# A change to a kernel

A Trainium2 kernel in raw Bass. Each change is traced through the code before it is run; then its result is given, and at the end why.

## The inputs

From the reference program:

~~~python
kernel_name = 'mk_conv_seq_d1_conv_nchw512_5f3a53'
_drawn_inputs = setup_inputs
def setup_inputs(seed: int = 0):
    np.random.seed(seed)
    _w = jnp.asarray
    def _rec_inputs():
        import jax
        import jax.numpy as jnp
        _gk = jax.random.key(seed)
        x = 7.22e-05 + 1 * jax.random.normal(jax.random.fold_in(_gk, 1), (16, 512, 32, 32), jnp.float32)
        return x
    x = _rec_inputs()
    def _L0_conv_setup():
        import jax, jax.numpy as jnp
        import numpy as np
        import math
        GROUPS = 32
        EPS = 1e-05
        NUM_HEADS = 8
        def group_norm(x, gamma, beta):
            B, C, T = x.shape
            xg = x.reshape(B, GROUPS, C // GROUPS, T)
            mean = xg.mean(axis=(2, 3), keepdims=True)
            var = xg.var(axis=(2, 3), keepdims=True)
            xn = (xg - mean) * jax.lax.rsqrt(var + EPS)
            return xn.reshape(B, C, T) * gamma[None, :, None] + beta[None, :, None]
        def qkv_attention(qkv, num_heads):
            B, C3, T = qkv.shape
            split = C3 // (3 * num_heads)
            q, k, v = jnp.split(qkv, 3, axis=1)
            scale = 1.0 / math.sqrt(math.sqrt(split))
            q = (q * scale).reshape(B * num_heads, split, T)
            k = (k * scale).reshape(B * num_heads, split, T)
            v = v.reshape(B * num_heads, split, T)
            w = jnp.einsum('bct,bcs->bts', q, k)
            w = jax.nn.softmax(w.astype(jnp.float32), axis=-1).astype(w.dtype)
            out = jnp.einsum('bts,bcs->bct', w, v)
            return out.reshape(B, -1, T)
        key = jax.random.key(seed)
        ks = jax.random.split(key, 6)
        B, C, H, W = (16, 512, 32, 32)
        x = jax.random.normal(ks[0], (B, C, H, W), dtype=jnp.float32)
        gamma = jnp.ones((C,), jnp.float32)
        beta = jnp.zeros((C,), jnp.float32)
        w_qkv = jax.random.normal(ks[1], (3 * C, C), jnp.float32) * (1.0 / math.sqrt(C))
        b_qkv = jax.random.normal(ks[2], (3 * C,), jnp.float32) * 0.01
        w_proj = jax.random.normal(ks[3], (C, C), jnp.float32) * (1.0 / math.sqrt(C))
        b_proj = jax.random.normal(ks[4], (C,), jnp.float32) * 0.01
        return {'x': x, 'gamma': gamma, 'beta': beta, 'w_qkv': w_qkv, 'b_qkv': b_qkv, 'w_proj': w_proj, 'b_proj': b_proj}
    _L0_conv_all = _L0_conv_setup()
    _L0_conv_in = {k: v for k, v in _L0_conv_all.items() if k in ('gamma', 'beta', 'w_qkv', 'b_qkv', 'w_proj', 'b_proj', )}
    del _L0_conv_all
    return {
        "x": x,
        "L0_conv_gamma": _L0_conv_in["gamma"],
        "L0_conv_beta": _L0_conv_in["beta"],
        "L0_conv_w_qkv": _L0_conv_in["w_qkv"],
        "L0_conv_b_qkv": _L0_conv_in["b_qkv"],
        "L0_conv_w_proj": _L0_conv_in["w_proj"],
        "L0_conv_b_proj": _L0_conv_in["b_proj"],
    }
def setup_inputs(seed=0):
    import zlib
    import numpy as np
    out = dict(_drawn_inputs(seed))
    spreads = {'L0_conv_gamma': (1.0, 0.2), 'L0_conv_beta': (0.0, 0.1)}
    factors = {'L0_conv_b_qkv': 5.983, 'L0_conv_b_proj': 6.11}
    for name, (base, spread) in spreads.items():
        noise = np.random.default_rng([zlib.crc32(name.encode()), seed]).standard_normal(out[name].shape)
        drawn = base * np.exp(spread * noise) if base else spread * noise
        out[name] = jnp.asarray(drawn.astype(out[name].dtype))
    for name, factor in factors.items():
        out[name] = (out[name] * factor).astype(out[name].dtype)
    return out
~~~

## The kernel

This version passes the check below. Parts that the changes do not touch are left out, as marked.

~~~python
import concourse.bass as bass
from concourse import mybir
from contextlib import ExitStack
B, C, T = 16, 512, 1024
HEADS, D, GROUPS, EPS = 8, 64, 32, 1e-5
P = 128
CT = C // P
PAIRS = HEADS // 2
HALF = T // 2
KT = T // P
STEPS = 2 * KT
QUARTER = HALF // 2
RING = 4
NORM_STEPS = (5, 7, 9, 11)
WS = 16.0
MS = 2048.0
def attention_block_kernel(nc, x, gamma, beta, w_qkv_t, b_qkv, w_proj_t, b_proj, out):
    f32, f16 = mybir.dt.float32, mybir.dt.float16
    ALU = mybir.AluOpType
    ACT = mybir.ActivationFunctionType
    AX = mybir.AxisListType
    x_v = x.rearrange("b (c p) t -> b p c t", p=P)
# ... lines 23 to 26 left out
    with ctx:
        def sb(name, shape, dt):
            return ctx.enter_context(nc.sbuf_tensor(name, shape, dt))
        def pb(name, shape, dt):
            return ctx.enter_context(nc.psum_tensor(name, shape, dt))
        def sem(name):
            return ctx.enter_context(nc.semaphore(name))
        wq_h = sb("wq_h", [P, CT, 3 * C], f16)
        wq_l = sb("wq_l", [P, CT, 3 * C], f16)
        wp_h = sb("wp_h", [P, CT, C], f16)
        wp_l = sb("wp_l", [P, CT, C], f16)
        x_sb = sb("x_sb", [P, CT, T], f32)
# ... lines 39 to 56 left out
        inv_all = sb("inv_all", [P, 2, HALF], f32)
        att32 = sb("att32", [P, 2, HALF], f32)
        ah = sb("ah", [P, PAIRS, T], f16)
        al = sb("al", [P, PAIRS, T], f16)
# ... lines 61 to 65 left out
        group_avg = sb("group_avg", [P, P], f32)
        bq16 = sb("bq16", [P, 3 * CT], f32)
        bias_raw = sb("bias_raw", [P, 3 * CT], f32)
        bproj = sb("bproj", [P, CT], f32)
        gam = sb("gam", [P, CT], f32)
        bet = sb("bet", [P, CT], f32)
        minus_half = sb("minus_half", [P, CT], f32)
        stats = sb("stats", [P, CT, 2, 6], f32)
# ... lines 74 to 82 left out
        gn_shift = sb("gn_shift", [P, CT], f32)
        resid_shift = sb("resid_shift", [P, CT], f32)
        slots = pb("slots", [P, 2, 2, HALF], f32)
        side = pb("side", [P, 2, HALF], f32)
        acc = pb("acc", [P, HALF], f32)
        sums = pb("sums", [P, HALF], f32)
        w_loaded = [sem(f"w_loaded{i}") for i in range(2)]
        small_loaded = sem("small_loaded")
        x_loaded = [sem(f"x_loaded{c}") for c in range(CT)]
        w_split_h = sem("w_split_h")
        w_split_l = sem("w_split_l")
        consts_ready = sem("consts_ready")
        rows_ready = sem("rows_ready")
        bias_ready = sem("bias_ready")
        stats_done = sem("stats_done")
        aggr_done = sem("aggr_done")
        gmean_summed = sem("gmean_summed")
        gmean_copied = sem("gmean_copied")
# ... lines 101 to 103 left out
        gvar_summed = sem("gvar_summed")
        var_eps_done = sem("var_eps_done")
        affine = sem("affine")
        xh_done = sem("xh_done")
        xn_done = sem("xn_done")
        xl_done = sem("xl_done")
        resid_done = sem("resid_done")
# ... lines 111 to 128 left out
        half_read = sem("half_read")
        inv_done = sem("inv_done")
        inv_spread = [sem(f"inv_spread{u}") for u in range(2)]
        att_scaled = sem("att_scaled")
        att_biased = sem("att_biased")
        att_hi = sem("att_hi")
        att_lo = sem("att_lo")
        proj_summed = sem("proj_summed")
# ... lines 137 to 139 left out
        STACKED = 12 * 16
        SPREAD = 8 * 16
        def raw_w(c):
            flat = resid[:, 2 * (c % 2):2 * (c % 2) + 2, :].rearrange("p a t -> p (a t)")
            return flat[:, 0:3 * C], flat[:, 3 * C:4 * C]
        def two_banks(t):
            return t.rearrange("p a t -> p (a t)")
        @block.sync
        def _(sp):
            sp.dma_start(bias_raw[:, :], b_qkv).then_inc(small_loaded, 16)
            sp.dma_start(bproj[:, :], b_proj).then_inc(small_loaded, 16)
            sp.dma_start(gam[:, :], gamma).then_inc(small_loaded, 16)
            sp.dma_start(bet[:, :], beta).then_inc(small_loaded, 16)
            for c in range(CT):
                sp.dma_start(x_sb[:, c, :], x_v[0, :, c, :]).then_inc(x_loaded[c], 16)
            for c in range(CT):
                if c >= 2:
                    sp.wait_ge(w_split_l, 2 * (c - 1))
                sp.dma_start(raw_w(c)[0], wqkv_v[:, c, :]).then_inc(w_loaded[c % 2], 16)
                sp.dma_start(raw_w(c)[1], wproj_v[:, c, :]).then_inc(w_loaded[c % 2], 16)
            def stack_pair(g, par):
                sp.wait_ge(qk_lo, 2 * g + 2)
# ... lines 162 to 185 left out
            def turn(b, before, after, p, first, last):
                g = b * PAIRS + p
                stack_max(g, p % 2)
                if not (first and p == 0):
                    spread_inverses(g - 1)
                if p == 0 and not first:
                    store_out(before)
                if not (last and p == PAIRS - 1):
                    if not (first and p == 0):
                        sp.wait_ge(scored, STEPS * g)
                    stack_pair(g + 1, (p + 1) % 2)
                if p == 1 and not last:
                    for c in range(CT):
                        sp.wait_ge(resid_done, CT * b + c + 1)
                        sp.dma_start(x_sb[:, c, :], x_v[after, :, c, :]).then_inc(x_loaded[c], 16)
# ... lines 201 to 214 left out
        def _(pool):
# ... lines 216 to 223 left out
            nc.gpsimd.affine_select(out=ga, in_=ga, compare_op=ALU.is_ge, fill=0.0,
                                    base=0, pattern=[[-n, P // n], [0, n]], channel_multiplier=1).then_inc(consts_ready, 1)
            pool.wait_ge(consts_ready, 4)
            nc.gpsimd.affine_select(out=ga, in_=ga, compare_op=ALU.is_ge, fill=0.0,
                                    base=n - 1, pattern=[[n, P // n], [0, n]], channel_multiplier=-1).then_inc(consts_ready, 1)
            nc.gpsimd.memset(minus_half[:, :], -0.5).then_inc(consts_ready, 1)
            pool.wait_ge(small_loaded, 64)
            pool.wait_ge(consts_ready, 6)
            def group_norm(nb):
                tt = nc.gpsimd.tensor_tensor
                if not isinstance(nb, int) or nb > 0:
                    pool.wait_ge(xl_done, CT * nb)
                pool.wait_ge(var_eps_done, nb + 1)
                tt(rstd[:, :], var_eps[:, :], minus_half[:, :], ALU.pow).then_inc(affine, 1)
                pool.wait_ge(affine, 5 * nb + 1)
                tt(gn_scale[:, :], rstd[:, :], gam[:, :], ALU.mult).then_inc(affine, 1)
                pool.wait_ge(affine, 5 * nb + 2)
                tt(mean_sc[:, :], gmean[:, :], gn_scale[:, :], ALU.mult).then_inc(affine, 1)
                pool.wait_ge(affine, 5 * nb + 3)
                tt(gn_shift[:, :], bet[:, :], mean_sc[:, :], ALU.subtract).then_inc(affine, 1)
                pool.wait_ge(affine, 5 * nb + 4)
                tt(resid_shift[:, :], gn_shift[:, :], bproj[:, :], ALU.add).then_inc(affine, 1)
                def full(c):
                    nc.gpsimd.tensor_scalar(xn32[:, c % 2, :], x_sb[:, c, :], gn_scale[:, c:c + 1], gn_shift[:, c:c + 1],
                                            ALU.mult, ALU.add).then_inc(xn_done, 1)
                def low(c):
                    pool.wait_ge(xh_done, CT * nb + c + 1)
                    pool.wait_ge(xn_done, CT * nb + c + 1)
                    if c:
                        pool.wait_ge(xl_done, CT * nb + c)
                    tt(xl[:, c, :], xn32[:, c % 2, :], xh[:, c, :], ALU.subtract).then_inc(xl_done, 1)
                full(0)
                full(1)
                low(0)
                for c in range(1, CT):
                    low(c)
                    if c + 1 < CT:
                        full(c + 1)
            def finish_pair(g, p):
                tt = nc.gpsimd.tensor_tensor
                for u in range(2):
                    pool.wait_ge(inv_spread[u], SPREAD * (g + 1))
                    tt(att32[:, u, :], att32[:, u, :], inv_all[:, u, :], ALU.mult).then_inc(att_scaled, 1)
                for u in range(2):
                    pool.wait_ge(att_hi, 2 * g + u + 1)
                    tt(al[:, p, u * HALF:(u + 1) * HALF], att32[:, u, :], ah[:, p, u * HALF:(u + 1) * HALF],
                       ALU.subtract).then_inc(att_lo, 1)
            def turn(b, p, first, last):
                if not (first and p == 0):
                    finish_pair(b * PAIRS + p - 1, (p - 1) % PAIRS)
                if p == 2 and not last:
                    group_norm(b + 1)
            group_norm(0)
            for p in range(PAIRS):
                turn(0, p, True, False)
            with pool.Fori(1, B - 1) as b:
# ... lines 280 to 285 left out
        def _(act):
            def normalise(nb, c):
                if c == 0:
                    act.wait_ge(affine, 5 * (nb + 1))
                    act.wait_ge(qk_summed, 2 * PAIRS * nb)
                nc.scalar.activation(xh[:, c, :], x_sb[:, c, :], ACT.Identity, bias=gn_shift[:, c:c + 1],
                                     scale=gn_scale[:, c:c + 1]).then_inc(xh_done, 1)
            def make_residual(b, c):
                nc.scalar.activation(resid[:, c, :], x_sb[:, c, :], ACT.Identity, bias=resid_shift[:, c:c + 1],
                                     scale=gn_scale[:, c:c + 1]).then_inc(resid_done, 1)
            def qk_high(g, i, p, first=False):
                if i == 0 and not first:
                    act.wait_ge(stacked, STACKED * g)
                    act.wait_ge(max_tile, STEPS * g)
                act.wait_ge(qk_summed, 2 * g + i + 1)
                src = slots[:, 0, :, :] if i == 0 else side[:, :, :]
                nc.scalar.activation(nat_h[:, i, :], two_banks(src), ACT.Identity,
                                     bias=bq16[:, i * CT + p:i * CT + p + 1]).then_inc(qk_hi, 1)
# ... lines 304 to 307 left out
            def numerators(g, s):
                n = g * STEPS + s
                act.wait_ge(scored, n + 1)
                if s >= 2:
                    act.wait_ge(pl_done, n - 1)
                nc.scalar.activation(p32[:, s % 2, :, :], slots[:, s % 2, :, :], ACT.Exp,
                                     scale=1.0 / MS).then_inc(exp_done, 1)
                act.wait_ge(exp_done, n + 1)
                if s >= RING:
                    act.wait_ge(pv_done, n - RING + 1)
                nc.scalar.activation(ph[:, s % RING, :, :], p32[:, s % 2, :, :], ACT.Copy).then_inc(ph_done, 1)
            def read_half(g, u, first=False):
                act.wait_ge(pv_done, g * STEPS + (u + 1) * KT)
                if not first:
                    act.wait_ge(att_lo, 2 * g)
                nc.scalar.activation(att32[:, u, :], acc[:, :], ACT.Copy)
                nc.scalar.activation(sums_sb[:, u, :], sums[:, 0:QUARTER], ACT.Copy).then_inc(half_read, 1)
            def finish_pair(g, p):
                for u in range(2):
                    act.wait_ge(att_scaled, 2 * g + u + 1)
                    nc.scalar.activation(att32[:, u, :], att32[:, u, :], ACT.Identity,
                                         bias=bq16[:, 2 * CT + p:2 * CT + p + 1]).then_inc(att_biased, 1)
                    act.wait_ge(att_biased, 2 * g + u + 1)
                    nc.scalar.activation(ah[:, p, u * HALF:(u + 1) * HALF], att32[:, u, :], ACT.Copy).then_inc(att_hi, 1)
            def turn(b, p, first, last):
                g = b * PAIRS + p
                has_next = not (last and p == PAIRS - 1)
                if has_next:
                    qk_high(g + 1, 0, (p + 1) % PAIRS)
                if not (first and p == 0):
                    read_half(g - 1, 1, first=first and p == 1)
                if p == 0:
                    v_high(b)
                    if not first:
                        finish_pair(g - 1, PAIRS - 1)
                if p == 1:
                    if not first:
                        act.wait_ge(out_ready, CT * b)
                    for c in range(CT):
                        make_residual(b, c)
                numerators(g, 0)
                numerators(g, 1)
                if has_next:
                    qk_high(g + 1, 1, (p + 1) % PAIRS)
                if p == 1:
                    act.wait_ge(proj_summed, CT * b)
                if p > 0:
                    finish_pair(g - 1, p - 1)
                for s in range(2, STEPS):
                    numerators(g, s)
                    if s == KT + 1:
# ... lines 359 to 369 left out
            qk_high(0, 1, 0)
            act.wait_ge(w_split_l, 2 * CT)
            for p in range(PAIRS):
                turn(0, p, True, False)
# ... lines 374 to 376 left out
            for p in range(PAIRS):
                turn(B - 1, p, False, True)
            read_half(B * PAIRS - 1, 1)
            finish_pair(B * PAIRS - 1, PAIRS - 1)
        @block.vector
        def _(dve):
            nc.vector.memset(ones[:, :], 1.0).then_inc(rows_ready, 1)
            nc.vector.memset(k_main[D:D + 1, :, :, :], MS).then_inc(rows_ready, 1)
            dve.wait_ge(small_loaded, 64)
            nc.vector.tensor_scalar(bq16[:, :], bias_raw[:, :], WS, None, ALU.mult).then_inc(bias_ready, 1)
            def gn_stats(nb):
                for c in range(CT):
                    dve.wait_ge(x_loaded[c], 16 * (nb + 1))
                    for a in range(2):
                        nc.vector.bn_stats(stats[:, c, a, :], x_sb[:, c, a * HALF:(a + 1) * HALF]).then_inc(stats_done, 1)
            def gn_aggregate():
                for c in range(CT):
                    nc.vector.bn_aggr(mv[:, c, :], stats[:, c, :, :].rearrange("p a s -> p (a s)")).then_inc(aggr_done, 1)
            def gn_center(nb):
                dve.wait_ge(gmean_summed, nb + 1)
                nc.vector.tensor_copy(gmean[:, :], acc[:, 0:CT]).then_inc(gmean_copied, 1)
                dve.wait_ge(gmean_copied, nb + 1)
                nc.vector.tensor_tensor(dev[:, :], mv[:, :, 0], gmean[:, :], ALU.subtract).then_inc(dev_done, 1)
                dve.wait_ge(dev_done, nb + 1)
                nc.vector.tensor_tensor(dev2[:, :], dev[:, :], dev[:, :], ALU.mult).then_inc(dev2_done, 1)
                dve.wait_ge(dev2_done, nb + 1)
                nc.vector.tensor_tensor(chan_var[:, :], dev2[:, :], mv[:, :, 1], ALU.add).then_inc(chan_var_done, 1)
            def gn_var(nb):
                dve.wait_ge(gvar_summed, nb + 1)
                nc.vector.tensor_scalar(var_eps[:, :], acc[:, 0:CT], EPS, None, ALU.add).then_inc(var_eps_done, 1)
            def qk_low(g, i, p):
                dve.wait_ge(qk_hi, 2 * g + i + 1)
                src = slots[:, 0, :, :] if i == 0 else side[:, :, :]
                nc.vector.scalar_tensor_tensor(
                    out=nat_l[:, i, :], in0=two_banks(src), scalar=bq16[:, i * CT + p:i * CT + p + 1],
                    in1=nat_h[:, i, :], op0=ALU.add, op1=ALU.subtract).then_inc(qk_lo, 1)
            def v_low(b):
                for j in range(KT // 2):
                    dve.wait_ge(v_hi, 4 * b + j + 1)
                    nc.vector.tensor_tensor(vl[:, 2 * j:2 * j + 2, :], slots[:, j % 2, :, :], vh[:, 2 * j:2 * j + 2, :],
                                            ALU.subtract).then_inc(v_lo, 1)
            def max_reduce(g, m):
                dve.wait_ge(max_tile, g * STEPS + m + 1)
                nc.vector.tensor_reduce(max_part[:, m // 2, m % 2, :], side[:, :, :], axis=AX.X,
                                        op=ALU.max).then_inc(max_reduced, 1)
            def max_finish(g, first=False):
                dve.wait_ge(max_reduced, (g + 1) * STEPS)
                nc.vector.tensor_tensor(max_all[:, :, :].rearrange("p h n -> p n h"), max_part[:, :, 0, :],
                                        max_part[:, :, 1, :], ALU.max).then_inc(max_combined, 1)
                dve.wait_ge(max_turned, g + 1)
                if not first:
                    dve.wait_ge(max_stacked, 32 * g)
                nc.vector.tensor_scalar(max_row[:, :], side[0:2 * KT, 0, 0:P], -1.0 / MS, None,
                                        ALU.mult).then_inc(max_scaled, 1)
            def low_numerators(g, s):
                n = g * STEPS + s
                dve.wait_ge(ph_done, n + 1)
                if s >= RING:
                    dve.wait_ge(pv_done, n - RING + 1)
                nc.vector.tensor_tensor(pl[:, s % RING, :, :], p32[:, s % 2, :, :], ph[:, s % RING, :, :],
                                        ALU.subtract).then_inc(pl_done, 1)
            def invert(g, u, first=False):
                dve.wait_ge(half_read, 2 * g + u + 1)
                if not first:
                    dve.wait_ge(inv_spread[u], SPREAD * g)
                nc.vector.reciprocal(inv_sum[:, u, :], sums_sb[:, u, :]).then_inc(inv_done, 1)
            def project(b, first=False):
                for j in range(CT):
                    dve.wait_ge(proj_summed, CT * b + j + 1)
                    if j >= 2 or not first:
                        dve.wait_ge(out_stored[j % 2], 16 * (CT // 2 * b + j // 2))
                    if j == 0:
                        dve.wait_ge(resid_done, CT * (b + 1))
                    nc.vector.scalar_tensor_tensor(
                        out=stage[:, j % 2, :], in0=two_banks(slots[:, j % 2, :, :]),
                        scalar=1.0 / (WS * WS), in1=resid[:, j, :], op0=ALU.mult, op1=ALU.add).then_inc(out_ready, 1)
            def turn(b, p, first, last):
                g = b * PAIRS + p
                has_next = not (last and p == PAIRS - 1)
                start = first and p == 0
                max_reduce(g, STEPS - 2)
                max_reduce(g, STEPS - 1)
                max_finish(g, first=start)
                if has_next:
                    qk_low(g + 1, 0, (p + 1) % PAIRS)
                if not start:
                    invert(g - 1, 0, first=first and p == 1)
                    invert(g - 1, 1, first=first and p == 1)
                if p == 0:
                    v_low(b)
                    if not first:
                        project(b - 1, first=isinstance(b, int) and b == 1)
                if p == 2 and not last:
                    gn_stats(b + 1)
                low_numerators(g, 0)
                if p == 2 and not last:
                    dve.wait_ge(stats_done, 2 * CT * (b + 2))
                low_numerators(g, 1)
                if p == 2 and not last:
                    gn_aggregate()
                if has_next:
                    qk_low(g + 1, 1, (p + 1) % PAIRS)
                if p == 2 and not last:
                    gn_center(b + 1)
                for s in range(2, STEPS):
                    if has_next:
                        max_reduce(g + 1, s - 2)
                    if p == 2 and not last and s == 2:
                        gn_var(b + 1)
                    low_numerators(g, s)
            gn_stats(0)
            dve.wait_ge(stats_done, 2 * CT)
            gn_aggregate()
            gn_center(0)
            gn_var(0)
            dve.wait_ge(bias_ready, 1)
            for c in range(CT):
                dve.wait_ge(w_split_h, 2 * c + 2)
                nc.vector.scalar_tensor_tensor(out=wq_l[:, c, :], in0=raw_w(c)[0], scalar=WS, in1=wq_h[:, c, :],
                                               op0=ALU.mult, op1=ALU.subtract).then_inc(w_split_l, 1)
                nc.vector.scalar_tensor_tensor(out=wp_l[:, c, :], in0=raw_w(c)[1], scalar=WS, in1=wp_h[:, c, :],
                                               op0=ALU.mult, op1=ALU.subtract).then_inc(w_split_l, 1)
            qk_low(0, 0, 0)
            qk_low(0, 1, 0)
            for m in range(STEPS - 2):
                max_reduce(0, m)
# ... lines 503 to 513 left out
        def _(pe):
            mm = nc.tensor.matmul
            pe.wait_ge(consts_ready, 6)
            pe.wait_ge(rows_ready, 2)
            def gn_group_mean(nb):
                pe.wait_ge(aggr_done, CT * (nb + 1))
                mm(acc[:, 0:CT], group_avg[:, :], mv[:, :, 0], start=True, stop=True).then_inc(gmean_summed, 1)
            def gn_group_var(nb):
                pe.wait_ge(chan_var_done, nb + 1)
                mm(acc[:, 0:CT], group_avg[:, :], chan_var[:, :], start=True, stop=True).then_inc(gvar_summed, 1)
            def three(bank, parts):
                last = None
                terms = [(w[i], m[j]) for w, m in parts for i, j in ((0, 0), (0, 1), (1, 0))]
                for t, (w, m) in enumerate(terms):
                    last = mm(bank, w, m, start=t == 0, stop=t == len(terms) - 1)
                return last
            def qk_project(i, a, p):
                cols = slice(i * C + p * P, i * C + (p + 1) * P)
                half = slice(a * HALF, (a + 1) * HALF)
                bank = slots[:, 0, a, :] if i == 0 else side[:, a, :]
                last = three(bank, [((wq_h[:, c, cols], wq_l[:, c, cols]), (xh[:, c, half], xl[:, c, half]))
                                    for c in range(CT)])
                if a == 1:
                    last.then_inc(qk_summed, 1)
            def v_project(b, free):
# ... lines 539 to 549 left out
            def max_pass(g, m):
                if m == 0:
                    pe.wait_ge(qk_lo, 2 * g + 2)
                else:
                    pe.wait_ge(max_reduced, g * STEPS + m)
                q0, k0 = (m // 2) * P, (m % 2) * HALF
                for h in range(2):
                    last = mm(side[:, h, :], nat_h[h * D:(h + 1) * D, 0, q0:q0 + P],
                              nat_h[h * D:(h + 1) * D, 1, k0:k0 + HALF], start=True, stop=True)
                last.then_inc(max_tile, 1)
            def max_turn(g):
                pe.wait_ge(max_combined, g + 1)
                nc.tensor.transpose(side[0:2 * KT, 0, 0:P], max_all[:, :, :].rearrange("p h n -> p (h n)"),
                                    ident[:, :]).then_inc(max_turned, 1)
            def score(g, par, s):
                if s >= 2:
                    pe.wait_ge(exp_done, g * STEPS + s - 1)
                u, st = s // KT, s % KT
                keys, queries = slice(st * P, (st + 1) * P), slice(u * HALF, (u + 1) * HALF)
                for h in range(2):
                    mm(slots[:, s % 2, h, :], k_cross[:, par, h, keys], q_cross[:, par, h, queries], start=True, stop=False)
                    last = mm(slots[:, s % 2, h, :], k_main[:, par, h, keys], q_main[:, par, h, queries], start=False, stop=True)
                last.then_inc(scored, 1)
            def weigh(g, p, s):
                u, st = s // KT, s % KT
                pe.wait_ge(pl_done, g * STEPS + s + 1)
                for i, (v, m) in enumerate(((vh, ph), (vl, ph), (vh, pl))):
                    for h in range(2):
                        c0 = p * P + h * D
                        mm(acc[h * D:(h + 1) * D, :], v[:, st, c0:c0 + D], m[:, s % RING, h, :],
                           start=st == 0 and i == 0, stop=st == KT - 1 and i == 2)
            def add_up(s):
                st = s % KT
                for i, m in enumerate((ph, pl)):
                    for h in range(2):
                        for q in range(2):
                            row = 32 * (2 * h + q)
                            last = mm(sums[row:row + 32, 0:QUARTER], ones[:, 0:32],
                                      m[:, s % RING, h, q * QUARTER:(q + 1) * QUARTER],
                                      start=st == 0 and i == 0, stop=st == KT - 1 and i == 1)
                last.then_inc(pv_done, 1)
            def project(b, free):
                for j in range(CT):
                    if j == 0:
                        pe.wait_ge(att_lo, 2 * PAIRS * (b + 1))
                    if j < 2:
                        free(j)
                    else:
                        pe.wait_ge(out_ready, CT * b + j - 1)
                    cols = slice(j * P, (j + 1) * P)
                    for a in range(2):
                        half = slice(a * HALF, (a + 1) * HALF)
                        last = three(slots[:, j % 2, a, :], [((wp_h[:, c, cols], wp_l[:, c, cols]),
                                                              (ah[:, c, half], al[:, c, half])) for c in range(PAIRS)])
                    last.then_inc(proj_summed, 1)
            def end_pair(g, p):
                for s in (STEPS - 2, STEPS - 1):
                    weigh(g, p, s)
                for s in (STEPS - 2, STEPS - 1):
                    add_up(s)
            def turn(b, p, first, last):
                g = b * PAIRS + p
                has_next = not (last and p == PAIRS - 1)
                start = first and p == 0
                max_pass(g, STEPS - 2)
                if has_next:
                    if p == PAIRS - 1:
                        pe.wait_ge(xl_done, CT * (b + 2))
                    if not start:
                        pe.wait_ge(exp_done, STEPS * g - 1)
                    qk_project(0, 0, (p + 1) % PAIRS)
                max_pass(g, STEPS - 1)
                if has_next:
                    qk_project(0, 1, (p + 1) % PAIRS)
                max_turn(g)
                if not start:
                    end_pair(g - 1, (p - 1) % PAIRS)
                if p == 0:
                    def slot_for_v(j):
                        if j == 0:
                            pe.wait_ge(qk_lo, 2 * (g + 1) + 1)
                        elif not start:
                            pe.wait_ge(exp_done, STEPS * g)
                    v_project(b, slot_for_v)
                if has_next:
# ... lines 635 to 644 left out
                elif has_next:
                    pe.wait_ge(qk_lo, 2 * (g + 1) + 1)
                    pe.wait_ge(exp_done, STEPS * g)
                else:
                    pe.wait_ge(exp_done, STEPS * g)
                score(g, p % 2, 0)
                score(g, p % 2, 1)
                if has_next:
                    qk_project(1, 1, (p + 1) % PAIRS)
                if p == 2 and not last:
                    pe.wait_ge(half_read, 2 * g)
                    gn_group_mean(b + 1)
                for s in range(2, STEPS, 2):
                    score(g, p % 2, s)
                    score(g, p % 2, s + 1)
                    if has_next:
                        max_pass(g + 1, s - 2)
                    if p == 2 and not last and s == 2:
                        gn_group_var(b + 1)
                        pe.wait_ge(var_eps_done, b + 2)
                    if s == 2 and not start:
                        pe.wait_ge(half_read, 2 * g)
                    if s == KT + 2:
                        pe.wait_ge(half_read, 2 * g + 1)
                    weigh(g, p, s - 2)
                    weigh(g, p, s - 1)
                    if has_next:
                        max_pass(g + 1, s - 1)
                    add_up(s - 2)
                    add_up(s - 1)
            gn_group_mean(0)
            gn_group_var(0)
            pe.wait_ge(w_split_l, 2 * CT)
            pe.wait_ge(xl_done, CT)
            pe.wait_ge(var_eps_done, 1)
            for i in range(2):
                for a in range(2):
                    qk_project(i, a, 0)
            for m in range(STEPS - 2):
                max_pass(0, m)
            pe.wait_ge(qk_lo, 2)
            for p in range(PAIRS):
                turn(0, p, True, False)
            with pe.Fori(1, B - 1) as b:
                for p in range(PAIRS):
                    turn(b, p, False, False)
            for p in range(PAIRS):
                turn(B - 1, p, False, True)
            g_end = B * PAIRS
            end_pair(g_end - 1, PAIRS - 1)
            project(B - 1, lambda j: pe.wait_ge(exp_done, STEPS * g_end - 1 + j))
def kernel(**inputs):
    import numpy as _np
# ... lines 698 to 712 left out
    for name, a in laid_out.items():
        a = _np.ascontiguousarray(a)
        arrays[name] = a
        args.append(nc.dram_tensor(name, a.shape, _mybir.dt.from_np(a.dtype), kind="ExternalInput").ap())
    y = nc.dram_tensor("y", (B, C, T), _mybir.dt.float32, kind="ExternalOutput").ap()
# ... lines 718 to 721 left out
~~~

## The check

Each version is built for the chip and then run in the instruction-level simulator with its race detector on. The run must end, and the outputs must be finite and agree with the reference within bounds. A version can fail by a data race, a semaphore race, a deadlock, NaN or inf, wrong values, a read of memory that it has not written, or a refusal by the build. The simulator fills memory that was never written with NaN and refuses most reads of bytes that still belong to an earlier tile.

## Change 1, to the kernel above

~~~diff
--- before.py
+++ after.py
@@ -66,6 +66,9 @@
         group_avg = sb("group_avg", [P, P], f32)
         bq16 = sb("bq16", [P, 3 * CT], f32)
         bias_raw = sb("bias_raw", [P, 3 * CT], f32)
+        bv_h = sb("bv_h", [P, CT], f16)
+        bv_l = sb("bv_l", [P, CT], f16)
+        bproj_raw = sb("bproj_raw", [P, CT], f32)
         bproj = sb("bproj", [P, CT], f32)
         gam = sb("gam", [P, CT], f32)
         bet = sb("bet", [P, CT], f32)
@@ -94,6 +97,9 @@
         consts_ready = sem("consts_ready")
         rows_ready = sem("rows_ready")
         bias_ready = sem("bias_ready")
+        bv_split = sem("bv_split")
+        bv_summed = sem("bv_summed")
+        bproj_ready = sem("bproj_ready")
         stats_done = sem("stats_done")
         aggr_done = sem("aggr_done")
         gmean_summed = sem("gmean_summed")
@@ -104,6 +110,7 @@
         gvar_summed = sem("gvar_summed")
         var_eps_done = sem("var_eps_done")
         affine = sem("affine")
+        resid_shifted = sem("resid_shifted")
         xh_done = sem("xh_done")
         xn_done = sem("xn_done")
         xl_done = sem("xl_done")
@@ -130,7 +137,6 @@
         inv_done = sem("inv_done")
         inv_spread = [sem(f"inv_spread{u}") for u in range(2)]
         att_scaled = sem("att_scaled")
-        att_biased = sem("att_biased")
         att_hi = sem("att_hi")
         att_lo = sem("att_lo")
         proj_summed = sem("proj_summed")
@@ -147,7 +153,7 @@
         @block.sync
         def _(sp):
             sp.dma_start(bias_raw[:, :], b_qkv).then_inc(small_loaded, 16)
-            sp.dma_start(bproj[:, :], b_proj).then_inc(small_loaded, 16)
+            sp.dma_start(bproj_raw[:, :], b_proj).then_inc(small_loaded, 16)
             sp.dma_start(gam[:, :], gamma).then_inc(small_loaded, 16)
             sp.dma_start(bet[:, :], beta).then_inc(small_loaded, 16)
             for c in range(CT):
@@ -229,20 +235,18 @@
             nc.gpsimd.memset(minus_half[:, :], -0.5).then_inc(consts_ready, 1)
             pool.wait_ge(small_loaded, 64)
             pool.wait_ge(consts_ready, 6)
-            def group_norm(nb):
+            def group_norm(nb, first=False):
                 tt = nc.gpsimd.tensor_tensor
-                if not isinstance(nb, int) or nb > 0:
+                if not first:
                     pool.wait_ge(xl_done, CT * nb)
                 pool.wait_ge(var_eps_done, nb + 1)
                 tt(rstd[:, :], var_eps[:, :], minus_half[:, :], ALU.pow).then_inc(affine, 1)
-                pool.wait_ge(affine, 5 * nb + 1)
+                pool.wait_ge(affine, 4 * nb + 1)
                 tt(gn_scale[:, :], rstd[:, :], gam[:, :], ALU.mult).then_inc(affine, 1)
-                pool.wait_ge(affine, 5 * nb + 2)
+                pool.wait_ge(affine, 4 * nb + 2)
                 tt(mean_sc[:, :], gmean[:, :], gn_scale[:, :], ALU.mult).then_inc(affine, 1)
-                pool.wait_ge(affine, 5 * nb + 3)
+                pool.wait_ge(affine, 4 * nb + 3)
                 tt(gn_shift[:, :], bet[:, :], mean_sc[:, :], ALU.subtract).then_inc(affine, 1)
-                pool.wait_ge(affine, 5 * nb + 4)
-                tt(resid_shift[:, :], gn_shift[:, :], bproj[:, :], ALU.add).then_inc(affine, 1)
                 def full(c):
                     nc.gpsimd.tensor_scalar(xn32[:, c % 2, :], x_sb[:, c, :], gn_scale[:, c:c + 1], gn_shift[:, c:c + 1],
                                             ALU.mult, ALU.add).then_inc(xn_done, 1)
@@ -252,6 +256,11 @@
                     if c:
                         pool.wait_ge(xl_done, CT * nb + c)
                     tt(xl[:, c, :], xn32[:, c % 2, :], xh[:, c, :], ALU.subtract).then_inc(xl_done, 1)
+                def shift_residual():
+                    tt(resid_shift[:, :], gn_shift[:, :], bproj[:, :], ALU.add).then_inc(resid_shifted, 1)
+                pool.wait_ge(affine, 4 * nb + 4)
+                if not first:
+                    shift_residual()
                 full(0)
                 full(1)
                 low(0)
@@ -259,21 +268,29 @@
                     low(c)
                     if c + 1 < CT:
                         full(c + 1)
+                if first:
+                    pool.wait_ge(bproj_ready, 1)
+                    shift_residual()
             def finish_pair(g, p):
                 tt = nc.gpsimd.tensor_tensor
+                halves = [slice(u * HALF, (u + 1) * HALF) for u in range(2)]
                 for u in range(2):
                     pool.wait_ge(inv_spread[u], SPREAD * (g + 1))
+                    tt(ah[:, p, halves[u]], att32[:, u, :], inv_all[:, u, :], ALU.mult).then_inc(att_hi, 1)
+                for u in range(2):
+                    pool.wait_ge(att_hi, 2 * g + u + 1)
                     tt(att32[:, u, :], att32[:, u, :], inv_all[:, u, :], ALU.mult).then_inc(att_scaled, 1)
                 for u in range(2):
-                    pool.wait_ge(att_hi, 2 * g + u + 1)
-                    tt(al[:, p, u * HALF:(u + 1) * HALF], att32[:, u, :], ah[:, p, u * HALF:(u + 1) * HALF],
-                       ALU.subtract).then_inc(att_lo, 1)
+                    pool.wait_ge(att_scaled, 2 * g + u + 1)
+                    tt(al[:, p, halves[u]], att32[:, u, :], ah[:, p, halves[u]], ALU.subtract).then_inc(att_lo, 1)
             def turn(b, p, first, last):
+                if p == 1 and not first:
+                    pool.wait_ge(proj_summed, CT * b)
                 if not (first and p == 0):
                     finish_pair(b * PAIRS + p - 1, (p - 1) % PAIRS)
                 if p == 2 and not last:
                     group_norm(b + 1)
-            group_norm(0)
+            group_norm(0, first=True)
             for p in range(PAIRS):
                 turn(0, p, True, False)
             with pool.Fori(1, B - 1) as b:
@@ -286,7 +303,7 @@
         def _(act):
             def normalise(nb, c):
                 if c == 0:
-                    act.wait_ge(affine, 5 * (nb + 1))
+                    act.wait_ge(affine, 4 * (nb + 1))
                     act.wait_ge(qk_summed, 2 * PAIRS * nb)
                 nc.scalar.activation(xh[:, c, :], x_sb[:, c, :], ACT.Identity, bias=gn_shift[:, c:c + 1],
                                      scale=gn_scale[:, c:c + 1]).then_inc(xh_done, 1)
@@ -322,37 +339,25 @@
                     act.wait_ge(att_lo, 2 * g)
                 nc.scalar.activation(att32[:, u, :], acc[:, :], ACT.Copy)
                 nc.scalar.activation(sums_sb[:, u, :], sums[:, 0:QUARTER], ACT.Copy).then_inc(half_read, 1)
-            def finish_pair(g, p):
-                for u in range(2):
-                    act.wait_ge(att_scaled, 2 * g + u + 1)
-                    nc.scalar.activation(att32[:, u, :], att32[:, u, :], ACT.Identity,
-                                         bias=bq16[:, 2 * CT + p:2 * CT + p + 1]).then_inc(att_biased, 1)
-                    act.wait_ge(att_biased, 2 * g + u + 1)
-                    nc.scalar.activation(ah[:, p, u * HALF:(u + 1) * HALF], att32[:, u, :], ACT.Copy).then_inc(att_hi, 1)
             def turn(b, p, first, last):
                 g = b * PAIRS + p
                 has_next = not (last and p == PAIRS - 1)
+                if not (first and p == 0):
+                    read_half(g - 1, 1, first=first and p == 1)
                 if has_next:
                     qk_high(g + 1, 0, (p + 1) % PAIRS)
-                if not (first and p == 0):
-                    read_half(g - 1, 1, first=first and p == 1)
                 if p == 0:
                     v_high(b)
-                    if not first:
-                        finish_pair(g - 1, PAIRS - 1)
                 if p == 1:
                     if not first:
                         act.wait_ge(out_ready, CT * b)
+                    act.wait_ge(resid_shifted, b + 1)
                     for c in range(CT):
                         make_residual(b, c)
                 numerators(g, 0)
                 numerators(g, 1)
                 if has_next:
                     qk_high(g + 1, 1, (p + 1) % PAIRS)
-                if p == 1:
-                    act.wait_ge(proj_summed, CT * b)
-                if p > 0:
-                    finish_pair(g - 1, p - 1)
                 for s in range(2, STEPS):
                     numerators(g, s)
                     if s == KT + 1:
@@ -377,18 +382,20 @@
             for p in range(PAIRS):
                 turn(B - 1, p, False, True)
             read_half(B * PAIRS - 1, 1)
-            finish_pair(B * PAIRS - 1, PAIRS - 1)
         @block.vector
         def _(dve):
             nc.vector.memset(ones[:, :], 1.0).then_inc(rows_ready, 1)
             nc.vector.memset(k_main[D:D + 1, :, :, :], MS).then_inc(rows_ready, 1)
             dve.wait_ge(small_loaded, 64)
             nc.vector.tensor_scalar(bq16[:, :], bias_raw[:, :], WS, None, ALU.mult).then_inc(bias_ready, 1)
-            def gn_stats(nb):
-                for c in range(CT):
-                    dve.wait_ge(x_loaded[c], 16 * (nb + 1))
-                    for a in range(2):
-                        nc.vector.bn_stats(stats[:, c, a, :], x_sb[:, c, a * HALF:(a + 1) * HALF]).then_inc(stats_done, 1)
+            dve.wait_ge(bias_ready, 1)
+            nc.vector.tensor_copy(bv_h[:, :], bq16[:, 2 * CT:3 * CT]).then_inc(bv_split, 1)
+            dve.wait_ge(bv_split, 1)
+            nc.vector.tensor_tensor(bv_l[:, :], bq16[:, 2 * CT:3 * CT], bv_h[:, :], ALU.subtract).then_inc(bv_split, 1)
+            def gn_stats(nb, c):
+                dve.wait_ge(x_loaded[c], 16 * (nb + 1))
+                for a in range(2):
+                    nc.vector.bn_stats(stats[:, c, a, :], x_sb[:, c, a * HALF:(a + 1) * HALF]).then_inc(stats_done, 1)
             def gn_aggregate():
                 for c in range(CT):
                     nc.vector.bn_aggr(mv[:, c, :], stats[:, c, :, :].rearrange("p a s -> p (a s)")).then_inc(aggr_done, 1)
@@ -419,10 +426,11 @@
                 dve.wait_ge(max_tile, g * STEPS + m + 1)
                 nc.vector.tensor_reduce(max_part[:, m // 2, m % 2, :], side[:, :, :], axis=AX.X,
                                         op=ALU.max).then_inc(max_reduced, 1)
-            def max_finish(g, first=False):
+            def max_combine(g):
                 dve.wait_ge(max_reduced, (g + 1) * STEPS)
                 nc.vector.tensor_tensor(max_all[:, :, :].rearrange("p h n -> p n h"), max_part[:, :, 0, :],
                                         max_part[:, :, 1, :], ALU.max).then_inc(max_combined, 1)
+            def max_finish(g, first=False):
                 dve.wait_ge(max_turned, g + 1)
                 if not first:
                     dve.wait_ge(max_stacked, 32 * g)
@@ -454,48 +462,60 @@
                 g = b * PAIRS + p
                 has_next = not (last and p == PAIRS - 1)
                 start = first and p == 0
+                norm = p == 2 and not last
+                if not start:
+                    invert(g - 1, 0, first=first and p == 1)
                 max_reduce(g, STEPS - 2)
+                if norm:
+                    gn_stats(b + 1, 0)
                 max_reduce(g, STEPS - 1)
+                max_combine(g)
+                if norm:
+                    gn_stats(b + 1, 1)
                 max_finish(g, first=start)
+                if norm:
+                    gn_stats(b + 1, 2)
+                    gn_stats(b + 1, 3)
+                if not start and not norm:
+                    invert(g - 1, 1, first=first and p == 1)
+                if norm:
+                    dve.wait_ge(stats_done, 2 * CT * (b + 2))
                 if has_next:
                     qk_low(g + 1, 0, (p + 1) % PAIRS)
-                if not start:
-                    invert(g - 1, 0, first=first and p == 1)
-                    invert(g - 1, 1, first=first and p == 1)
+                if norm:
+                    gn_aggregate()
+                    invert(g - 1, 1)
                 if p == 0:
                     v_low(b)
                     if not first:
                         project(b - 1, first=isinstance(b, int) and b == 1)
-                if p == 2 and not last:
-                    gn_stats(b + 1)
+                if norm:
+                    gn_center(b + 1)
                 low_numerators(g, 0)
-                if p == 2 and not last:
-                    dve.wait_ge(stats_done, 2 * CT * (b + 2))
+                if norm:
+                    gn_var(b + 1)
                 low_numerators(g, 1)
-                if p == 2 and not last:
-                    gn_aggregate()
                 if has_next:
                     qk_low(g + 1, 1, (p + 1) % PAIRS)
-                if p == 2 and not last:
-                    gn_center(b + 1)
                 for s in range(2, STEPS):
                     if has_next:
                         max_reduce(g + 1, s - 2)
-                    if p == 2 and not last and s == 2:
-                        gn_var(b + 1)
                     low_numerators(g, s)
-            gn_stats(0)
+            for c in range(CT):
+                gn_stats(0, c)
             dve.wait_ge(stats_done, 2 * CT)
             gn_aggregate()
             gn_center(0)
             gn_var(0)
-            dve.wait_ge(bias_ready, 1)
             for c in range(CT):
                 dve.wait_ge(w_split_h, 2 * c + 2)
                 nc.vector.scalar_tensor_tensor(out=wq_l[:, c, :], in0=raw_w(c)[0], scalar=WS, in1=wq_h[:, c, :],
                                                op0=ALU.mult, op1=ALU.subtract).then_inc(w_split_l, 1)
                 nc.vector.scalar_tensor_tensor(out=wp_l[:, c, :], in0=raw_w(c)[1], scalar=WS, in1=wp_h[:, c, :],
                                                op0=ALU.mult, op1=ALU.subtract).then_inc(w_split_l, 1)
+            dve.wait_ge(bv_summed, 1)
+            nc.vector.scalar_tensor_tensor(out=bproj[:, :], in0=acc[:, 0:CT], scalar=1.0 / (WS * WS), in1=bproj_raw[:, :],
+                                           op0=ALU.mult, op1=ALU.add).then_inc(bproj_ready, 1)
             qk_low(0, 0, 0)
             qk_low(0, 1, 0)
             for m in range(STEPS - 2):
@@ -521,18 +541,20 @@
             def gn_group_var(nb):
                 pe.wait_ge(chan_var_done, nb + 1)
                 mm(acc[:, 0:CT], group_avg[:, :], chan_var[:, :], start=True, stop=True).then_inc(gvar_summed, 1)
-            def three(bank, parts):
+            def three(bank, parts, midway=None):
                 last = None
                 terms = [(w[i], m[j]) for w, m in parts for i, j in ((0, 0), (0, 1), (1, 0))]
                 for t, (w, m) in enumerate(terms):
+                    if midway and t == len(terms) // 2:
+                        midway()
                     last = mm(bank, w, m, start=t == 0, stop=t == len(terms) - 1)
                 return last
-            def qk_project(i, a, p):
+            def qk_project(i, a, p, midway=None):
                 cols = slice(i * C + p * P, i * C + (p + 1) * P)
                 half = slice(a * HALF, (a + 1) * HALF)
                 bank = slots[:, 0, a, :] if i == 0 else side[:, a, :]
                 last = three(bank, [((wq_h[:, c, cols], wq_l[:, c, cols]), (xh[:, c, half], xl[:, c, half]))
-                                    for c in range(CT)])
+                                    for c in range(CT)], midway)
                 if a == 1:
                     last.then_inc(qk_summed, 1)
             def v_project(b, free):
@@ -602,28 +624,29 @@
                         last = three(slots[:, j % 2, a, :], [((wp_h[:, c, cols], wp_l[:, c, cols]),
                                                               (ah[:, c, half], al[:, c, half])) for c in range(PAIRS)])
                     last.then_inc(proj_summed, 1)
-            def end_pair(g, p):
-                for s in (STEPS - 2, STEPS - 1):
-                    weigh(g, p, s)
-                for s in (STEPS - 2, STEPS - 1):
-                    add_up(s)
             def turn(b, p, first, last):
                 g = b * PAIRS + p
                 has_next = not (last and p == PAIRS - 1)
                 start = first and p == 0
-                max_pass(g, STEPS - 2)
+                norm = p == 2 and not last
                 if has_next:
                     if p == PAIRS - 1:
                         pe.wait_ge(xl_done, CT * (b + 2))
                     if not start:
                         pe.wait_ge(exp_done, STEPS * g - 1)
                     qk_project(0, 0, (p + 1) % PAIRS)
+                max_pass(g, STEPS - 2)
+                if not start:
+                    weigh(g - 1, (p - 1) % PAIRS, STEPS - 2)
+                    weigh(g - 1, (p - 1) % PAIRS, STEPS - 1)
                 max_pass(g, STEPS - 1)
+                if not start:
+                    add_up(STEPS - 2)
+                    add_up(STEPS - 1)
                 if has_next:
-                    qk_project(0, 1, (p + 1) % PAIRS)
-                max_turn(g)
-                if not start:
-                    end_pair(g - 1, (p - 1) % PAIRS)
+                    qk_project(0, 1, (p + 1) % PAIRS, midway=lambda: max_turn(g))
+                else:
+                    max_turn(g)
                 if p == 0:
                     def slot_for_v(j):
                         if j == 0:
@@ -649,18 +672,19 @@
                     pe.wait_ge(exp_done, STEPS * g)
                 score(g, p % 2, 0)
                 score(g, p % 2, 1)
+                if norm:
+                    pe.wait_ge(half_read, 2 * g)
+                    gn_group_mean(b + 1)
                 if has_next:
                     qk_project(1, 1, (p + 1) % PAIRS)
-                if p == 2 and not last:
-                    pe.wait_ge(half_read, 2 * g)
-                    gn_group_mean(b + 1)
+                if norm:
+                    gn_group_var(b + 1)
                 for s in range(2, STEPS, 2):
                     score(g, p % 2, s)
                     score(g, p % 2, s + 1)
-                    if has_next:
+                    if has_next and s > 2:
                         max_pass(g + 1, s - 2)
-                    if p == 2 and not last and s == 2:
-                        gn_group_var(b + 1)
+                    if norm and s == 2:
                         pe.wait_ge(var_eps_done, b + 2)
                     if s == 2 and not start:
                         pe.wait_ge(half_read, 2 * g)
@@ -668,21 +692,32 @@
                         pe.wait_ge(half_read, 2 * g + 1)
                     weigh(g, p, s - 2)
                     weigh(g, p, s - 1)
-                    if has_next:
+                    if has_next and s == 2:
+                        max_pass(g + 1, 0)
+                    elif has_next:
                         max_pass(g + 1, s - 1)
                     add_up(s - 2)
                     add_up(s - 1)
+                    if has_next and s == 2:
+                        max_pass(g + 1, 1)
             gn_group_mean(0)
             gn_group_var(0)
             pe.wait_ge(w_split_l, 2 * CT)
+            pe.wait_ge(var_eps_done, 1)
+            pe.wait_ge(bv_split, 2)
+            for j in range(CT):
+                cols = slice(j * P, (j + 1) * P)
+                last = three(acc[:, j:j + 1], [((wp_h[:, c, cols], wp_l[:, c, cols]),
+                                                (bv_h[:, c:c + 1], bv_l[:, c:c + 1])) for c in range(CT)])
+            last.then_inc(bv_summed, 1)
             pe.wait_ge(xl_done, CT)
-            pe.wait_ge(var_eps_done, 1)
             for i in range(2):
                 for a in range(2):
                     qk_project(i, a, 0)
             for m in range(STEPS - 2):
                 max_pass(0, m)
             pe.wait_ge(qk_lo, 2)
+            pe.wait_ge(bproj_ready, 1)
             for p in range(PAIRS):
                 turn(0, p, True, False)
             with pe.Fori(1, B - 1) as b:
@@ -691,7 +726,10 @@
             for p in range(PAIRS):
                 turn(B - 1, p, False, True)
             g_end = B * PAIRS
-            end_pair(g_end - 1, PAIRS - 1)
+            for s in (STEPS - 2, STEPS - 1):
+                weigh(g_end - 1, PAIRS - 1, s)
+            for s in (STEPS - 2, STEPS - 1):
+                add_up(s)
             project(B - 1, lambda j: pe.wait_ge(exp_done, STEPS * g_end - 1 + j))
 def kernel(**inputs):
     import numpy as _np
~~~

### Trace

1. Hunks in order.
- SBUF: `bv_h`, `bv_l` (f16 [128,4]) and `bproj_raw` are added. Semaphores: `bv_split`, `bv_summed`, `bproj_ready`, `resid_shifted` are added and `att_biased` removed.
- SP: `b_proj` lands in `bproj_raw`.
- Pool `group_norm`: `affine` counts 4 per batch, and `resid_shift` gets its own increment.
- Pool `finish_pair`: writes `ah`, then `att32` in place, then `al`. Pool waits on `proj_summed` at p == 1.
- ACT: `finish_pair` and its waits go; `read_half(g-1, 1)` precedes `qk_high(g+1, 0)`; a `resid_shifted` wait is added.
- DVE: V bias split, `gn_stats(nb, c)`, `max_combine` split off, the turn reordered, `bproj` computed from `acc`.
- PE: `midway` in `three`; `weigh`/`add_up` spread between the max passes; the norm matmuls moved; passes 0 and 1 moved; bias matmuls into `acc[:, j:j+1]`.
Lines partly left out: kernel, spread_inverses, stack_max, stack_pair, store_out, turn, v_high, v_project. They are not guessed at.

2. Is the algebra right? The old path added `bq16[:, 2*CT+p]` (WS·b) to normalised attention, then projected with WS·W and scaled by 1/(WS·WS). The new path forms sum_c (WS·W)(WS·b_v), scales it by 1/(WS·WS) and adds `bproj_raw`. Pair index p and contraction index c name the same 128 channels. The result reaches the output through `resid_shift` and `resid`. The values agree, with the same high/low split.

3. Bias matmuls. Four groups follow one another in one `acc` bank, each with `start` on its first of 12 matmuls. Does a later start spoil an earlier column? The Trainium skill's PSUM page says `first_mm` clears bits over the bank, not data, and each earlier group is already finished. Columns 0 to 3 stay readable. Operands are f16 [128,128] and [128,1]; the output is fp32. `bv_h` and `bv_l` are written before `bv_split` reaches 2, which PE awaits, and `wp_l` is covered by `w_split_l` 8 (DVE itself waited for `w_split_h`). The earlier reader of `acc`, `gn_var(0)`, is closed by `pe.wait_ge(var_eps_done, 1)`.

4. `bproj` on DVE reads one PSUM input after `bv_summed` 1, and `bproj_raw` was covered by `small_loaded` 64. The next `acc` writer, a `weigh` in the turns, follows `pe.wait_ge(bproj_ready, 1)`. Could startup cycle? PE's bias work needs DVE's V bias split, its weight split and `gn_var`. Pool waits for `bproj_ready` only after its last `low`, so `xl_done` 4 is already under way. ACT waits for `resid_shifted` only in turn 1. No cycle.

5. `affine`: batch 0 gives 1..4, batch 1 gives 5..8; the waits 4nb+1..4nb+4 and ACT's 4(nb+1) match. `resid_shift` for nb = 1: can it overwrite what `make_residual(0)` reads? Pool first awaits `var_eps_done` 2, which follows `bn_stats`, which follows `x_loaded` 32, which SP starts after `resid_done`. Those increments close it. The same chain covers Pool's read of `gn_shift` in `shift_residual` before its rewrite, because ACT awaited `resid_shifted`.

6. Pool `finish_pair(g)`. The first products increment `att_hi` to 2g+1 and 2g+2. The in-place product waits `att_hi, 2*g + u + 1`, so the read of `att32` ends first. `al` waits `att_scaled, 2*g + u + 1`, reached only after `att_hi`. `inv_all` is now read twice; can the next spread overwrite it? `inv_done` for g+1 follows `half_read`, which follows ACT's `att_lo` wait of 2(g+1), which ends all Pool reads of pair g. That same wait protects `att32` and `sums_sb`.

7. Removed ACT waits: `proj_summed, CT*b` protected `ah`. Pool now holds it at (b, 1), before writing `ah[:, 0]`. At (b, 0) it writes pair 3 of batch b-1; the projection of b-2 was awaited at (b-1, 1). Project b-1 needs `att_lo` 8b, which Pool supplies at (b, 0), before its wait. Closed.

8. PE turn start, g = 1. `qk_project(0, 0)` waits `exp_done` 15, step 14 of pair 0, so slot 0 is free. Pass 14 needs `max_reduced` 30, supplied by DVE's s = 15 trip. `weigh` 14, 15 need `pl_done` 15 and 16, from the preceding DVE turn. Pass 15 needs `max_reduced` 31; DVE first runs `invert(0, 0)`, whose `half_read` 1 came mid-turn. Then `max_combine` releases `max_turn`, midway through a `slots[:,0,1]` group; it writes `side` after both reductions awaited by `max_reduced`. Different bank, so no clash.

9. ACT's `read_half(g-1, 1)` needs `pv_done` 16g, now issued before the second Q half. `qk_high` needs `max_tile` 16(g+1), `stacked` and `qk_summed`, none requiring ACT's later work. Ring slots at s < 4, and `p32` at s < 2, are covered by that 16g: it follows `add_up`, after `weigh` awaited all `pl_done`. `vh` is rewritten later too.

10. Norm turn, b = 0, g = 2. `x_loaded` 32 depends on ACT turn 1 and SP turn 1. `gn_stats` ends before `stats_done` 16 releases `gn_aggregate`. PE scores 0 and 1, awaits `half_read` 4 (`read_half(1, 1)`), and runs the mean. DVE's `gn_center` precedes `low_numerators(2, 0)`; does PE need that numerator first? No: mean, K projection and variance need only `aggr_done` and `chan_var_done` from this work. `gn_var` follows numerator 0, and PE awaits `var_eps_done` 2 before `weigh` touches `acc`. `mv` is ordered by `aggr_done` through `gmean_summed`.
The delayed `invert(1, 1)` comes after `half_read` 4 and blocks SP's spread, which scores 0 and 1 of pair 2 do not need.

11. Main loop. At s = 2: scores 2, 3, `weigh` 0, 1 (`pl_done` 16g+2, before DVE's first new reduction), pass 0, add-ups, pass 1. Pass 1 needs one reduction, DVE's first act at s = 2. At s = 4, pass 2 needs two; DVE gives the second at s = 3 after numerator 2, whose `scored` is done. At s = 14, passes 12, 13 run; 14, 15 open the next turn: sixteen in all. ACT's numerator 4 needs `pv_done` 16g+1, from the s = 2 add-up. No cycle.

12. At p == 3 the `xl_done` 4(b+2) wait precedes pass 14. Pool's norm work and ACT's steps 5 to 11 belong to turn 2 and need nothing from PE turn 3. For the last pair `has_next` is false and `max_turn` runs directly; the final four calls replace `end_pair`. Growth in SBUF is 32 bytes of payload per partition.

13. No fault found on the printed lines. The riskiest new access is Pool's write of `ah` against PE's projection reads, closed by `pool.wait_ge(proj_summed, CT * b)`; next is the bias sum in `acc`, closed by the `bproj_ready` wait. The forecast is a pass, with the left-out lines as the residual risk.

Verdict before the run: it passes the check (chance of passing: 88 in 100).

### Result

The version passed the check.

## Why change 1 passed

A near version failed with a data race:

~~~text
RaceCondition: Single-core race (core 0)
READ(gn_shift) without proper synchronization with prior op WRITE(gn_shift) which is Pool instruction #15, but this READ is only synchronized with Pool instructions through #14.
Prior Instruction I-657 :  PL TensorTensor wait:S[affine]>=3 out=[dt.float32@gn_shift_set:[[4, 128], [1, 4]]] in=[dt.float32@bet_set:[[4, 128], [1, 4]], dt.float32@mean_sc_set:[[4, 128], [1, 4]]] op=AluOpType.subtract  update:S[affine]++1
[cut]
~~~

From that version to this one:

~~~diff
--- before.py
+++ after.py
@@ -236,7 +236,7 @@
             pool.wait_ge(small_loaded, 64)
             pool.wait_ge(consts_ready, 6)
-            def group_norm(nb):
+            def group_norm(nb, first=False):
                 tt = nc.gpsimd.tensor_tensor
-                if not isinstance(nb, int) or nb > 0:
+                if not first:
                     pool.wait_ge(xl_done, CT * nb)
                 pool.wait_ge(var_eps_done, nb + 1)
@@ -257,4 +257,9 @@
                         pool.wait_ge(xl_done, CT * nb + c)
                     tt(xl[:, c, :], xn32[:, c % 2, :], xh[:, c, :], ALU.subtract).then_inc(xl_done, 1)
+                def shift_residual():
+                    tt(resid_shift[:, :], gn_shift[:, :], bproj[:, :], ALU.add).then_inc(resid_shifted, 1)
+                pool.wait_ge(affine, 4 * nb + 4)
+                if not first:
+                    shift_residual()
                 full(0)
                 full(1)
@@ -264,7 +269,7 @@
                     if c + 1 < CT:
                         full(c + 1)
-                if isinstance(nb, int) and nb == 0:
+                if first:
                     pool.wait_ge(bproj_ready, 1)
-                tt(resid_shift[:, :], gn_shift[:, :], bproj[:, :], ALU.add).then_inc(resid_shifted, 1)
+                    shift_residual()
             def finish_pair(g, p):
                 tt = nc.gpsimd.tensor_tensor
@@ -286,5 +291,5 @@
                 if p == 2 and not last:
                     group_norm(b + 1)
-            group_norm(0)
+            group_norm(0, first=True)
             for p in range(PAIRS):
                 turn(0, p, True, False)
~~~

The weak place is `group_norm` on Pool: `gn_shift` is written by `tt(gn_shift[:, :], bet[:, :], mean_sc[:, :], ALU.subtract)` and read by Pool's own next instructions. The line that keeps it right is `pool.wait_ge(affine, 4 * nb + 4)`, placed before both `shift_residual()` and `full(0)`. For batch 0 the write raises `affine` to 4 and the wait asks for 4.

The near version had no such wait. Its message names the write as I-657, waiting on `S[affine]>=3`, Pool instruction #15, and a READ synchronized only through #14, the `mean_sc` product that raises `affine` to 3. The reader is not named. It is likely the `tensor_scalar` of `full(0)`, which followed the write directly; ACT's `normalise` waits for 4 and so is covered.

In the kernel before the change `pool.wait_ge(affine, 5 * nb + 4)` stood before the `resid_shift` add and thereby covered `full(0)` too. Moving that add to the end took the wait with it.

The deciding rule, for the simulator's race detector, is that a Pool read of what the previous Pool instruction wrote needs a wait that covers that write or an explicit drain; program order does not count. What the near version would give on a chip is not run.

The trace in hindsight. The forecast was right. Step 5 comes closest to deciding it: it counts `affine` 1 to 4 and matches the waits up to 4nb+4, but never names the read of `gn_shift` in `full(0)` that the last wait protects. Step 13 puts the greatest risk at `pool.wait_ge(proj_summed, CT * b)` instead, so the near version's fault was not singled out. Step 8 leans on the left-out ACT line for `half_read` 1 arriving mid-turn. The pass settles, for the simulator, the doubt about left-out lines in step 13 and the wait orders of steps 8 to 11.

To carry over. When an instruction that a wait precedes is moved or given its own semaphore on Pool, check which later Pool reads relied on that same wait, and that one still covers the last write before the first read.
